# A change to a kernel

A Trainium2 kernel in Tile. Each change is traced through the code before it is run; then its result is given, and at the end why.

## The inputs

The reference program's inputs, by name, type and shape:

~~~text
x: float32 [4, 512, 288]
cond_1152: float32 [4, 288]
L0_cond_P: float32 [288, 64]
L0_cond_W: float32 [2016, 288]
L0_cond_b: float32 [2016]
L1_cond_W_qkv: float32 [288, 864]
L1_cond_b_qkv: float32 [864]
L1_cond_W_proj: float32 [288, 288]
L1_cond_b_proj: float32 [288]
L1_cond_W_fc1: float32 [288, 1152]
L1_cond_b_fc1: float32 [1152]
L1_cond_W_fc2: float32 [1152, 288]
L1_cond_b_fc2: float32 [288]
L1_cond_W_ada: float32 [288, 1728]
L1_cond_b_ada: float32 [1728]
L2_cond_w_qkv: float32 [288, 864]
L2_cond_b_qkv: float32 [864]
L2_cond_w_proj: float32 [288, 288]
L2_cond_b_proj: float32 [288]
L2_cond_qn_g: float32 [18]
L2_cond_qn_b: float32 [18]
L2_cond_kn_g: float32 [18]
L2_cond_kn_b: float32 [18]
L2_cond_w1: float32 [288, 1152]
L2_cond_b1: float32 [1152]
L2_cond_w2: float32 [1152, 288]
L2_cond_b2: float32 [288]
L2_cond_w_ada: float32 [288, 1728]
L2_cond_b_ada: float32 [1728]
L3_cond_w_adaln: float32 [288, 1728]
L3_cond_b_adaln: float32 [1728]
L3_cond_w_qkv: float32 [288, 864]
L3_cond_b_qkv: float32 [864]
L3_cond_w_proj: float32 [288, 288]
L3_cond_b_proj: float32 [288]
L3_cond_w_gate: float32 [288, 4]
L3_cond_w1: float32 [4, 288, 1152]
L3_cond_b1: float32 [4, 1152]
L3_cond_w2: float32 [4, 1152, 288]
L3_cond_b2: float32 [4, 288]
~~~

## The kernel

This version passes the check below. Parts that the changes do not touch are left out, as marked.

~~~python
import itertools
from contextlib import ExitStack
import concourse.bass as bass
import concourse.tile as tile
from concourse import mybir
from concourse._compat import with_exitstack
from concourse.masks import make_identity
F32 = mybir.dt.float32
U32 = mybir.dt.uint32
AF = mybir.ActivationFunctionType
ALU = mybir.AluOpType
AX = mybir.AxisListType
PSUM = bass.MemoryType.PSUM
B, T, C = 4, 512, 288
NT = 4
KC, KP = 3, 96
KW, TAIL, STRIPS = 2, 32, 3
H, HD, HS = 16, 18, 32
VS = HD + 1
NG = 4
HP = 7
QP = HP * HD
# ... lines 23 to 26 left out
FF = 1152
NF = FF // 128
NE = 4
# ... lines 30 to 34 left out
TS = 256
TILES = (2 * B * T + NE * (TS - 1)) // TS
HI = B * T // 128
XW = KW * 128 + STRIPS * TAIL
DIAG = 1e-30
@with_exitstack
def cond_seq_kernel(ctx: ExitStack, tc: tile.TileContext, a: dict, out: bass.AP):
    nc = tc.nc
    pinned = [False]
# ... lines 44 to 54 left out
    dma = nc.sync.dma_start
    ctx.enter_context(nc.allow_non_contiguous_dma(reason="small vectors and padded heads"))
    const = ctx.enter_context(tc.tile_pool(name="const", bufs=1))
    wattn = ctx.enter_context(tc.tile_pool(name="wattn", bufs=2))
    wmlp = ctx.enter_context(tc.tile_pool(name="wmlp", bufs=1))
    work = ctx.enter_context(tc.tile_pool(name="work", bufs=2))
    mods = ctx.enter_context(tc.tile_pool(name="mods", bufs=1))
    ps = ctx.enter_context(tc.tile_pool(name="ps", bufs=2, space=PSUM))
    blocks = ctx.enter_context(ExitStack())
    fixed = blocks.enter_context(tc.tile_pool(name="fixed", bufs=1))
    def pmm(name):
        return ps.tile([128, 512], F32, tag="mm", name=name, bufs=3)
    def pbig(name):
        return ps.tile([128, 2, 512], F32, tag="big", name=name)
    def pacc(name):
        return ps.tile([128, 512], F32, tag="acc", name=name, bufs=1)
# ... lines 71 to 81 left out
    ident = const.tile([128, 128], F32, name="ident")
# ... lines 83 to 91 left out
    for base, mult in ((0, 1), (HD - 1, -1)):
        nc.gpsimd.affine_select(
            out=varsel, in_=varsel, compare_op=ALU.is_ge, fill=0.0, base=base,
            pattern=[[-mult * HD, HP], [0, HD]], channel_multiplier=mult,
# ... lines 96 to 100 left out
    hT = [const.tile([128, KW + 1, T], F32, name=f"hT{i}") for i in range(2)]
# ... lines 102 to 108 left out
    def load(t, src):
        tc.keep_in_program_order(dma(t, src))
    def load_features(t, src):
        load(t[:, 0:KW, :], src[0:KW * 128].rearrange("(k p) n -> p k n", p=128))
        for i in range(STRIPS):
            load(t[strip(i), KW, :], src[KW * 128:])
# ... lines 115 to 162 left out
    def load_mlp(l, w1, b1, w2, pool=None):
        w1, b1, w2 = (a[v] if isinstance(v, str) else v for v in (w1, b1, w2))
        pool = pool or wmlp
        t1 = pool.tile([128, KW + 1, FF], F32, tag="w1", name=f"w1_{l}")
# ... lines 167 to 169 left out
        t2 = pool.tile([128, NF, C], F32, tag="w2", name=f"w2_{l}")
# ... lines 171 to 178 left out
    rows = ctx.enter_context(tc.tile_pool(name="rows", bufs=1, space=bass.MemoryType.DRAM))
# ... lines 180 to 182 left out
    xtab = rows.tile([B * T, XW + C], F32, name="xtab")
    mrow = rows.tile([3, B, C], F32, name="mrow")
# ... lines 185 to 220 left out
    def load_ada(n):
# ... lines 222 to 224 left out
        cols = slice(n % 2 * 3 * C, (n % 2 + 1) * 3 * C)
        load(wa[0:KP], a[w][:, cols].rearrange("(k p) n -> p k n", p=KP))
        load(wa[KP:KP + 1, KC - 1, :], row(a[bias][cols]))
    def borrow(i, name, p, n):
        shape, tag = (([128, KW + 1, FF], "w1"), ([128, NF, C], "w2"))[i]
        t = wmlp.tile(shape, F32, tag=tag, name=name)
        return t.rearrange("p k n -> p (k n)")[0:p, 0:n]
# ... lines 232 to 280 left out
    with tc.tile_pool(name="l0", bufs=1) as l0, tc.tile_pool(name="l0w", bufs=2) as l0w, \
            tc.tile_pool(name="scratch", bufs=1, space=bass.MemoryType.DRAM) as scratch:
        X = l0.tile([D, 2 * D], F32, name="X")
# ... lines 284 to 297 left out
        nc.gpsimd.affine_select(out=minus, in_=minus, compare_op=ALU.is_gt, fill=0.0, base=0,
                                pattern=[[-1, D]], channel_multiplier=1)
# ... lines 300 to 328 left out
        def skew_and_exp():
# ... lines 330 to 374 left out
            nc.gpsimd.affine_select(out=up, in_=up, compare_op=ALU.is_gt, fill=0.0, base=0,
                                    pattern=[[0, B], [1, D]], channel_multiplier=-1)
# ... lines 377 to 455 left out
        pinned[0] = True
        main, fills, side = skew_and_exp(), clear(), itertools.chain(project_P(), first_modulations())
# ... lines 458 to 474 left out
        for _ in main:
            pass
        for _ in side:
# ... lines 478 to 480 left out
        norm, sign4 = dg[:, 0:1], dg[:, 1:2]
# ... lines 482 to 495 left out
    def rotate(n):
# ... lines 497 to 510 left out
        for j in range(NT):
            ps = pmm(f"p_xr{2 * n}_{j}"), pacc(f"p_xr{2 * n + 1}_{j}")
# ... lines 513 to 519 left out
    NB, LOOK = 3 * B, 10
    def normalize(l, part, b, after=None):
        xn = []
        mv = work.tile([128, NT, 2], F32, tag="mv", name=f"mv{l}_{part}_{b}")
        for j in range(NT):
            while after is not None and (after, j) not in done:
                yield False
            s6 = work.tile([128, 6], F32, tag="s6", name=f"s6_{l}_{part}_{b}_{j}", bufs=4)
            vector.bn_stats(s6, x[b][:, j, :])
            vector.bn_aggr(mv[:, j, :], s6)
            yield True
        r = work.tile([128, 2, NT], F32, tag="rstd", name=f"rstd{l}_{part}_{b}")
        y, t, var = r[:, 0, :], r[:, 1, :], mv[:, :, 1]
        scalar.activation(y, var, AF.Ln, bias=eps6)
        scalar.activation(y, y, AF.Exp, scale=-0.5)
        yield True
        vector.scalar_tensor_tensor(t, var, 1e-6, y, ALU.add, ALU.mult)
        vector.tensor_mul(t, t, y)
        vector.tensor_scalar(t, t, -0.5, 1.5, ALU.mult, ALU.add)
        vector.tensor_mul(y, y, t)
        yield True
        for j in range(NT):
            t = work.tile([128, C], F32, tag="xn", name=f"xn{l}_{part}_{b}_{j}", bufs=8)
            vector.tensor_scalar(t, x[b][:, j, :], mv[:, j, 0:1], y[:, j:j + 1], ALU.subtract, ALU.mult)
            xn.append(t)
            yield True
        XN[l, part, b] = xn
    XN, done = {}, set()
    def layernorm(l, part, b, dst, norm):
        for _ in norm:
            pass
        for _ in to_featT(dst, b, XN.pop((l, part, b)), modT[l][:, 2 * part + 1], modT[l][:, 2 * part], 2 + part):
            yield 0.6
    def to_tokens(l, part, b, rows):
        p = pmm(f"p_gate{l}_{part}_{b}")
        r = (2 * l + part) * B + b
        matmul(p[:, :C], ident[:6 * B, r:r + 1].to_broadcast([6 * B, 128]), rows, start=True, stop=True)
        return p
    def gate(l, part, b):
        p = to_tokens(l, part, b, grow)
        t = work.tile([128, C], F32, tag="gate", name=f"gate{l}_{part}_{b}")
        scalar.copy(t, p[:, :C])
        return t
    def add_gated(l, part, b, j, src, g):
        t = work.tile([128, C], F32, tag="gated", name=f"gated{l}_{part}_{b}_{j}", bufs=3)
        vector.tensor_mul(t, src, g)
        nc.gpsimd.tensor_add(x[b][:, j, :], x[b][:, j, :], t)
    def hidden(pool, tag, bufs, l, b, h, w1, b1, func, between=lambda: None):
        gs = []
        for f0 in range(0, NF, 3):
            p = pbig(f"p_h{l}_{b}_{f0}")
            p = [p[:, 0, :], p[:, 1, :], pmm(f"p_h{l}_{b}_{f0 + 2}")]
            cols = [slice((f0 + i) * 128, (f0 + i + 1) * 128) for i in range(3)]
            for i in range(3):
                for k in range(KW):
                    matmul(p[i], w1[:, k, cols[i]], h[:, k, :], start=(k == 0), stop=False)
            for i in range(3):
                matmul(p[i], w1[strip(i), KW, cols[i]], h[strip(i), KW, :], start=False, stop=True)
            for i in range(3):
                f = f0 + i
                if f % 2 == 0:
                    t = pool.tile([128, 2, T], F32, tag=tag, name=f"hid{l}_{b}_{f}", bufs=bufs)
                scalar.activation(t[:, f % 2, :], p[i], func, bias=b1[:, f:f + 1])
                gs.append(t[:, f % 2, :])
            if f0 == 0:
                between()
        return gs
    def mlp_out(l, b, j, gs, w2):
        p = pmm(f"p_y{l}_{b}_{j}")
        for f in range(NF):
            matmul(p[:, :C], gs[f][:, j * 128:(j + 1) * 128], w2[:, f, :], start=(f == 0), stop=(f == NF - 1))
        return p[:, :C]
    def expert_tile(w):
        t1, t2, t3, t4 = 0, (KW + 1) * FF, (KW + 1) * FF + NF * C, (KW + 1) * FF + NF * C + NF
        return (w[:, t1:t2].rearrange("p (k n) -> p k n", n=FF), w[:, t2:t3].rearrange("p (f c) -> p f c", c=C),
                w[:, t3:t4], w[:, t4:])
    def fill_table(part):
        e, part = divmod(part, 2)
        t1, t2, t3, t4 = expert_tile(etab[e * 128:(e + 1) * 128])
        w1 = a["L3_cond_w1"][e]
        if part == 0:
            for k in range(KW):
                load(t1[:, k], w1[k * 128:(k + 1) * 128])
            for i in range(128 // TAIL):
                load(t1[strip(i), KW], w1[KW * 128:])
        else:
# ... lines 606 to 611 stand in the diff
        def head_norms():
            for n, name in enumerate(("n_g", "n_b")):
                r = at.tile([1, 2, HD], F32, tag="r18", name=f"r{name}")
                for s, w in enumerate(("L2_cond_q", "L2_cond_k")):
                    load(r[:, s, :], row(a[w + name]))
                nc.gpsimd.tensor_scalar_mul(r[:, 0, :], r[:, 0, :], SCALE)
                t = at.tile([128, 2, T], F32, tag="e", name=f"rr{name}", bufs=6)[0:1].rearrange("p s n -> p (s n)")[:, 0:QK]
                for s in range(2):
                    nc.gpsimd.tensor_copy(t[:, s * C:(s + 1) * C].rearrange("p (h d) -> p h d", d=HD),
                                          r[:, s:s + 1, :].to_broadcast([1, H, HD]))
                gains.append(to_columns(f"q{name}", t))
        def project(n, norm):
            l, b = divmod(n, B)
            wqk, wv = WA[l][:2]
            h = hT[0]
            yield from layernorm(l, 0, b, h, norm)
            qd = scratch.tile([2 * H, HD, T], F32, tag="qd", name=f"qd{n}")
            flat = qd.rearrange("h d t -> (h d) t")
            def qk_job(m):
                w = min(QP, QK - m * QP)
                cols = slice(m * QP, m * QP + w)
                p = pmm(f"p_qk{n}_{m}")
                def evict():
                    bias = QB[l][0:w, m:m + 1]
                    t = at.tile([QP, T], F32, tag="stage", name=f"stage{n}_{m}", bufs=3)[0:w]
                    if l != 1:
                        scalar.activation(t, p[0:w], AF.Identity, bias=bias, scale=scol[0:w, m:m + 1])
                    else:
                        tmp = at.tile([128, 2, T], F32, tag="e", name=f"tmp{n}_{m}", bufs=6)
                        sq, rs = tmp[0:w, 0, :], tmp[0:w, 1, :]
                        scalar.activation(sq, p[0:w], AF.Square, bias=bias)
                        vector.tensor_scalar(t, p[0:w], bias, None, ALU.add)
                        yield 0.0
                        pv = pmm(f"p_var{n}_{m}")
                        matmul(pv[0:w], varsel.rearrange("p h d -> p (h d)")[0:w, 0:w], sq, start=True, stop=True)
                        scalar.activation(rs, pv[0:w], AF.Ln, bias=eps5[0:w])
                        scalar.activation(rs, rs, AF.Exp, scale=-0.5)
                        yield 0.86
                        vector.scalar_tensor_tensor(t, t, gains[0][0:w, m:m + 1], rs, ALU.mult, ALU.mult)
                        nc.gpsimd.tensor_scalar(t, t, gains[1][0:w, m:m + 1], None, ALU.add)
                    dma(flat[cols], t)
                return p[0:w], 0.86, lambda k, r: (wqk[r, k, cols], h[r, k, :]), evict
            def v_job(j):
                p = pmm(f"p_v{n}_{j}")
                def evict():
                    vector.tensor_copy(V[n % 2][:, j, :, 0:HD], p[:, :C].rearrange("p (h d) -> p h d", d=HD))
                    yield from ()
                return p[:, :C], 0.49, lambda k, r: (h[r, k, j * 128:(j + 1) * 128], wv[r, k, :]), evict
            jobs = [(qk_job, m) for m in range(NQ)] + [(v_job, j) for j in range(NT)]
            for i in range(0, len(jobs), 2):
                pair = []
                for job, arg in jobs[i:i + 2]:
                    p, cost, operands, evict = job(arg)
                    for k in range(KW):
                        matmul(p, *operands(k, slice(0, 128)), start=(k == 0), stop=False)
                        yield cost
                    pair.append((p, operands, evict))
                for q, (p, operands, evict) in enumerate(pair):
                    matmul(p, *operands(KW, strip(q)), start=False, stop=True)
                later = [e for e in [evict() for p, operands, evict in pair] if next(e, None) is not None]
                yield 0.95
                for e in later:
                    yield from e
                if i <= NQ - 1 < i + 2:
                    src = qd.rearrange("(s g i) d t -> s i d g t", s=2, i=4)
                    for s, t in enumerate((Q[n % 2], K[n % 2])):
                        for q in range(4):
                            dma(t[q * HS:q * HS + HD], src[s, q])
                    dma(Q[n % 2].rearrange("(i r) g t -> i r (g t)", r=HS)[:, HD], zero_row)
                    there.add(n)
                    yield None
        def maxima(G, step):
            n, g = divmod(G, NG)
            j, hp = divmod(step, 2)
            p = pbig(f"p_s{G}_{step}")
            for i in range(2):
                r = slice((2 * hp + i) * HS, (2 * hp + i + 1) * HS)
                matmul(p[:, i, :], Q[n % 2][r, g, j * 128:(j + 1) * 128], K[n % 2][r, g, :], start=True, stop=True)
            vector.tensor_reduce(M[G % 2][:, j, 2 * hp:2 * hp + 2, HD:HD + 1], p, AX.X, ALU.max)
# ... lines 691 to 734 left out
        def finish(n, inverse):
# ... lines 736 to 738 left out
            gt = gate(l, 0, b)
            yield 0.5
            for j in range(NT):
                p = pmm(f"p_o{n}_{j}")
                for m in range(NO):
                    r = slice(0, QP if m < NO - 1 else LO + 1)
                    matmul(p[:, :C], oc[r, m, j * 128:(j + 1) * 128], WA[l][2][r, m, :],
                           start=(m == 0), stop=(m == NO - 1))
                add_gated(l, 0, b, j, p[:, :C], gt)
                done.add((n, j))
                yield 1.47
        def mlp(n):
# ... lines 751 to 755 left out
            gt = gate(l, 1, b)
            gs = hidden(at, "e", 6, l, b, hT[1], w1, b1, (AF.Gelu_apprx_tanh, AF.Gelu)[l], give_values)
            preload()
            for j in range(NT):
                add_gated(l, 1, b, j, mlp_out(l, b, j, gs, w2), gt)
        def attend(n, fill, total, norms):
            left = 0.0
            for step in range(8 * NG):
# ... lines 764 to 766 left out
                if ahead < NG * NB:
                    while ahead // NG not in there:
                        next(fill)
                    maxima(ahead, mstep)
                E.append(weigh(G, s))
                if s == 8 - 2 and G + 1 < NG * NB:
# ... lines 773 to 775 left out
                left += total / (8 * NG) + (0.5 if s % 2 else -0.5)
                next(norms, None)
                while left > 0:
                    cost = next(fill, "end")
# ... lines 780 to 782 left out
                if s % 2:
                    ready.append((G, s // 2))
            for _ in fill:
                pass
            for _ in norms:
                pass
        def give_values():
            if not ready:
                return
            G, c = ready.pop()
            if c == 0:
                PO[0] = pacc(f"p_av{G}")
            sum_values(G, PO[0], c, E[:2])
            del E[:2]
            if c == NT - 1:
                t = at.tile([128, T], F32, tag="o", name=f"o{G}", bufs=3)
                scalar.copy(t, PO[0])
                n, g = divmod(G, NG)
                if g == 0:
                    S[n] = (scratch.tile([H, T], F32, tag="sd", name=f"sd{n}"),
                            scratch.tile([H, HD, T], F32, tag="od", name=f"od{n}"))
                dma(S[n][0][4 * g:4 * g + 4, :], t.rearrange("(h r) c -> h r c", r=HS)[:, HD])
                for h in range(4):
                    dma(S[n][1][4 * g + h], t[h * HS:h * HS + HD])
        def at_steps(gen, order):
            for c in order:
                if c == "I":
                    next(gen, None)
                yield c == "I"
        def first_ready(gens):
            while gens:
                for g in list(gens):
                    did = next(g, None)
                    if did:
                        break
                    if did is None:
                        gens.remove(g)
                yield
        def until_none(gen):
            for cost in gen:
# ... lines 823 to 828 stand in the diff
        head_biases(0)
        norm = normalize(0, 0, 0)
        for _ in norm:
            pass
        norm1 = normalize(0, 0, 1)
        rest = rotate(1)
        sent = False
        for cost in project(0, norm):
            next(norm1, None)
            sent = sent or cost is None
            if sent and cost == 0.95:
                next(rest, None)
        norm = norm1
        for t in range(LOOK):
            maxima(*divmod(t, 8))
            if t == 8:
                take_maxima(0)
            next(norm, None)
            next(rest, None)
        for n in range(NB):
            l, b = divmod(n, B)
            last = n and divmod(n - 1, B)
            fill, side, total = [], [], 0.0
            if n == 1 or n == B + 1:
                WA.append(load_attn(l + 1, *(("L2_cond_w_qkv", "L2_cond_b_qkv", "L2_cond_w_proj", "L2_cond_b_proj"),
                                             ("L3_cond_w_qkv", "L3_cond_b_qkv", "L3_cond_w_proj", "L3_cond_b_proj"))[l]))
            if n == 2 or n == B + 2:
                if l == 0:
                    center_heads(1)
            if n + 1 < NB:
                new = project(n + 1, norm)
                fill.append(until_none(new))
                total += 15.3 + (4.5 if (n + 1) // B == 1 else 0.0)
            if n:
                inverse = invert(n - 1)
                side.append(at_steps(inverse, "..I..I.....III"))
                fill.append(finish(n - 1, inverse))
                total += 6.4
            if n + 1 < NB:
                fill.append(new)
                total += 5.7
            if n and last[0] < 2:
                norm2 = normalize(last[0], 1, last[1], n - 1)
# ... lines 872 to 877 stand in the diff
                projection_bias(0)
            if n + 2 < NB:
                norm = normalize((n + 2) // B, 0, (n + 2) % B)
                side.append(norm)
            if 2 <= n < 2 + 2 * NE:
                fill_table(n - 2)
            attend(n, itertools.chain(*fill), total, first_ready(side))
            if n == 2 or n == B + 2:
                projection_bias(l + 1)
                head_biases(l + 1)
                if l == 0:
                    head_norms()
            if n == 0:
                WM.append(load_mlp(0, "L1_cond_W_fc1", "L1_cond_b_fc1", "L1_cond_W_fc2"))
                nc.gpsimd.tensor_mul(gbias, gbias, grow)
            if 1 <= n <= 2 * B:
                mlp(n - 1)
# ... lines 895 to 1101 stand in the diff
        def gather_tokens(t):
            for h in range(2):
                g = XG[t, h] = pool2.tile([128, XW + C], F32, tag="xg", name=f"xg{t}_{h}", bufs=6)
                gather(g, xtab, idx[:, 2 * t + h:2 * t + h + 1])
        def gather_weights(t):
            W[t] = pool2.tile([128, etab.shape[1]], F32, tag="W", name=f"W{t}")
            gather(W[t], etab, widx[:, t:t + 1])
        def tokens_T(t):
            h = HT[t] = pool2.tile([128, KW + 1, TS], F32, tag="hTe", name=f"hTe{t}")
            p, q = pmm(f"p_te{t}"), pmm(f"p_tf{t}")
            for i in range(2):
                cols = slice(i * 128, (i + 1) * 128)
                for k in range(KW):
                    transpose(p[:, k * TS + i * 128:k * TS + (i + 1) * 128], XG[t, i][:, k * 128:(k + 1) * 128], ident)
# ... lines 1116 to 1122 stand in the diff
        tokens_T(0)
        for t in range(TILES):
            w1, w2, b1, b2 = expert_tile(W.pop(t))
            h = HT.pop(t)
            g = (borrow(0, f"hide{t}", 128, NF * TS).rearrange("p (f n) -> p f n", n=TS) if t % 2
                 else pool.tile([128, NF, TS], F32, tag="hid", name=f"hide{t}"))
            for f0 in range(0, NF, 3):
                p = pbig(f"p_he{t}_{f0}")
                p = [p[:, 0, :TS], p[:, 1, :TS], pmm(f"p_he{t}_{f0 + 2}")[:, :TS]]
                cols = [slice((f0 + i) * 128, (f0 + i + 1) * 128) for i in range(3)]
                for i in range(3):
                    for k in range(KW):
                        matmul(p[i], w1[:, k, cols[i]], h[:, k, :], start=(k == 0), stop=False)
                for i in range(3):
                    matmul(p[i], w1[strip(i), KW, cols[i]], h[strip(i), KW, :], start=False, stop=True)
                for i in range(3):
                    f = f0 + i
                    scalar.activation(g[:, f], p[i], AF.Gelu_apprx_tanh, bias=b1[:, f:f + 1])
            if t + 1 < TILES:
                tokens_T(t + 1)
            if t + 2 < TILES:
                gather_tokens(t + 2)
            ys = []
            for i in range(2):
                p = pmm(f"p_ye{t}_{i}")
                for f in range(NF):
                    matmul(p[:, :C], g[:, f, i * 128:(i + 1) * 128], w2[:, f, :], start=(f == 0), stop=(f == NF - 1))
                y = work.tile([128, C], F32, tag="gated", name=f"ye{t}_{i}", bufs=3)
                n = 2 * t + i
                vector.tensor_add(y, p[:, :C], b2)
                vector.scalar_tensor_tensor(y, y, wt[:, n:n + 1], XG.pop((t, i))[:, XW:], ALU.mult, ALU.mult)
                ys.append((y, n))
            if t + 2 < TILES:
                gather_weights(t + 2)
            for y, n in ys:
                tc.keep_in_program_order(nc.gpsimd.indirect_dma_start(
                    out_rows, bass.IndirectOffsetOnAxis(ap=idx[:, n:n + 1], axis=0), y, None, compute_op=ALU.add))
_INS = ['x', 'cond_1152', 'L0_cond_P', 'L0_cond_W', 'L0_cond_b',
# ... lines 1161 to 1166 left out
        'L3_cond_b_proj', 'L3_cond_w_gate', 'L3_cond_w1', 'L3_cond_b1', 'L3_cond_w2', 'L3_cond_b2']
_OUTS = [((4, 512, 288), 'float32')]
def kernel(**inputs):
# ... lines 1170 to 1172 left out
    from concourse import mybir as _mybir
    from concourse.bass_utils import run_bass_kernel_spmd as _run
    nc = _bacc.Bacc("TRN2", target_bir_lowering=False, num_devices=1)
    arrays, args = {}, {}
    for name in _INS:
        v = _np.ascontiguousarray(inputs[name])
        arrays[f"in_{name}_dram"] = v
        args[name] = nc.dram_tensor(f"in_{name}_dram", v.shape, _mybir.dt.from_np(v.dtype), kind="ExternalInput").ap()
    outs = []
    for i, (shape, dtype) in enumerate(_OUTS):
        dt = _mybir.dt.from_np(_np.dtype(dtype))
        outs.append(nc.dram_tensor(f"out_{i}_dram", shape, dt, kind="ExternalOutput").ap())
# ... lines 1185 to 1188 left out
~~~

## The check

Each version is built for the chip and then run in the instruction-level simulator with its race detector on. The run must end, and the outputs must be finite and agree with the reference within bounds. A version can fail by a data race, a semaphore race, a deadlock, NaN or inf, wrong values, a read of memory that it has not written, or a refusal by the build. The simulator fills memory that was never written with NaN and refuses most reads of bytes that still belong to an earlier tile. Tile gives a tile its slot at its first write; tiles of one tag take their slots in the order in which the code first writes them, while other ready work may be reordered; a deadlock over slots is found when the kernel is built.

## Change 1, to the kernel above

~~~diff
--- before.py
+++ after.py
@@ -606,6 +606,204 @@
             load(t2, a["L3_cond_w2"][e].rearrange("(f p) c -> p f c", p=128))
             load(t3, a["L3_cond_b1"][e].rearrange("(f p) -> p f", p=128))
             load(t4, row(a["L3_cond_b2"][e]).to_broadcast([128, C]))
+    def wide(t, shape):
+        return t.to_broadcast(shape)
+    R = {}
+    def prepare_routes():
+        arena, at = borrow(0, "arena", 128, (KW + 1) * FF), [0]
+        def tl(name, *dims):
+            n = 1
+            for d in dims:
+                n *= d
+            t = arena[:, at[0]:at[0] + n]
+            at[0] += n
+            names = [f"d{i}" for i in range(len(dims))]
+            if len(dims) > 1:
+                t = t.rearrange(f"p ({' '.join(names)}) -> p {' '.join(names)}", **{k: d for k, d in zip(names[1:], dims[1:])})
+            R[name] = t
+            return t
+        def iota(t, base, pattern, mult):
+            nc.gpsimd.iota(t, pattern=pattern, base=base, channel_multiplier=mult, allow_small_or_imprecise_dtypes=True)
+        wg = tl("wg", KW + 1, NE)
+        load(wg[:, 0:KW, :], a["L3_cond_w_gate"][0:KW * 128].rearrange("(k p) n -> p k n", p=128))
+        load(wg[0:TAIL, KW, :], a["L3_cond_w_gate"][KW * 128:])
+        iota(tl("iota128", 128), 0, [[1, 128]], 0)
+        t = tl("before", 128)
+        nc.gpsimd.memset(t, 1.0)
+        nc.gpsimd.affine_select(out=t, in_=t, compare_op=ALU.is_gt, fill=0.0, base=0,
+                                pattern=[[1, 128]], channel_multiplier=-1)
+        nc.gpsimd.memset(tl("all1", 128), 1.0)
+        iota(tl("back", B * NT), B * T - 1, [[-128, B * NT]], -1)
+        iota(tl("token4", B, NT, NE), 0, [[T, B], [1, NT], [0, NE]], NT)
+        steps = tl("steps", HI + 1)
+        iota(steps, 0, [[128, HI + 1]], 0)
+        lower = tl("lower", NE, NE)
+        nc.gpsimd.memset(lower, 0.0)
+        for e in range(1, NE):
+            nc.gpsimd.memset(lower[:, e, 0:e], 1.0)
+        own = tl("own", 2, NE)
+        nc.gpsimd.memset(own, 0.0)
+        for e in range(NE):
+            nc.gpsimd.memset(own[e * 32:(e + 1) * 32, 1, e:e + 1], 1.0)
+            if e:
+                nc.gpsimd.memset(own[e * 32:(e + 1) * 32, 0, 0:e], 1.0)
+        part = tl("part", 1)
+        iota(part, 0, [[0, 1]], 1)
+        ge = tl("ge7", 7)
+        fl = tl("fl", 2)
+        vector.tensor_scalar(ge, steps[:, 1:8], 0.125, part, ALU.mult, ALU.is_le)
+        vector.tensor_reduce(fl[:, 0:1], ge, AX.X, ALU.add)
+        vector.tensor_reduce(fl[:, 1:2], ge[:, 1::2], AX.X, ALU.add)
+        high, isw, isid, last, isid3, room = (tl(n, 1) for n in ("high", "isw", "isid", "last", "isid3", "room"))
+        vector.scalar_tensor_tensor(high, fl[:, 0:1], -16.0, part, ALU.mult, ALU.add)
+        vector.scalar_tensor_tensor(isw, fl[:, 1:2], -2.0, fl[:, 0:1], ALU.mult, ALU.add)
+        vector.tensor_scalar(isid, isw, -1.0, 1.0, ALU.mult, ALU.add)
+        vector.tensor_scalar(last, fl[:, 1:2], NE - 1.0, None, ALU.is_equal)
+        vector.tensor_mul(isid3, isid, last)
+        vector.scalar_tensor_tensor(room, last, -1000.0, high, ALU.mult, ALU.add)
+        nc.gpsimd.memset(tl("count", B * NT + 1, NE)[:, 0:1], 0.0)
+        tl("table", 128)
+        for name, dims in (("mods", (2, C)), ("gt", (NT, NE, NE)), ("gte", (NT, NE, NE)), ("lg", (NT, NE)),
+                           ("rank", (NT, NE)), ("m", (NT, NE)), ("mx", (NT, 1)), ("pos", (NT * NE,)),
+                           ("above", (NT * NE, HI + 1)), ("lo", (NT * NE,)), ("hw", (NT * NE, 2, HI))):
+            tl(name, *dims)
+        for b in range(B):
+            load(xtab[b * T:(b + 1) * T, XW:], mrow[2, b:b + 1].to_broadcast([T, C]))
+    def load_mods(b):
+        for i in range(2):
+            load(R["mods"][:, i], mrow[i, b:b + 1].to_broadcast([128, C]))
+        nc.gpsimd.tensor_scalar_add(R["mods"][:, 1], R["mods"][:, 1], 1.0)
+    def route(b):
+        l, n16, h = 2, NT * NE, hT[1]
+        xn = XN.pop((l, 1, b))
+        shift, scale = R["mods"][:, 0], R["mods"][:, 1]
+        for j in range(NT):
+            vector.tensor_mul(xn[j], xn[j], scale)
+            (nc.gpsimd if b < B - 1 else vector).tensor_add(xn[j], xn[j], shift)
+            rows_j = xtab[b * T:(b + 1) * T].rearrange("(p j) c -> p j c", j=NT)[:, j]
+            dma(rows_j[:, 0:C], xn[j])
+            dma(rows_j[:, C:XW].rearrange("p (i t) -> p i t", t=TAIL),
+                wide(xn[j][:, C - TAIL:].rearrange("p (o t) -> p o t", o=1), [128, STRIPS - 1, TAIL]))
+            yield 0.6
+        for k in range(KW + 1):
+            p = pmm(f"p_r{b}_{k}")
+            w = 128 if k < KW else TAIL
+            for j in range(NT):
+                transpose(p[:w, j * 128:(j + 1) * 128], xn[j][:, k * 128:k * 128 + w], ident)
+            scalar.copy(h[:w, k], p[:w])
+            yield 0.6
+        load(out[b].rearrange("(p j) c -> p j c", j=NT), x[b])
+        yield 0.6
+        p = pmm(f"p_logit{b}")
+        for j in range(NT):
+            for k in range(KW + 1):
+                r = slice(0, 128 if k < KW else TAIL)
+                matmul(p[:, j * NE:(j + 1) * NE], h[r, k, j * 128:(j + 1) * 128], R["wg"][r, k, :],
+                       start=(k == 0), stop=(k == KW))
+            if j % 2:
+                yield 1.6
+        lg, rank, m, gt, ge, mx = (R[n] for n in ("lg", "rank", "m", "gt", "gte", "mx"))
+        vector.tensor_copy(lg.rearrange("p j e -> p (j e)"), p[:, :n16])
+        S4 = [128, NT, NE, NE]
+        other, mine = wide(lg.rearrange("p j (o e) -> p j o e", o=1), S4), wide(lg.rearrange("p j (e o) -> p j e o", o=1), S4)
+        vector.tensor_tensor(gt, other, mine, ALU.is_gt)
+        vector.tensor_tensor(ge, other, mine, ALU.is_ge)
+        vector.tensor_mul(ge, ge, wide(R["lower"].rearrange("p (o e) f -> p o e f", o=1), S4))
+        yield 0.6
+        vector.tensor_tensor(gt, gt, ge, ALU.max)
+        vector.tensor_reduce(rank.rearrange("p j (e o) -> p j e o", o=1), gt, AX.X, ALU.add)
+        vector.tensor_scalar(m, rank, 1.5, None, ALU.is_lt)
+        count = R["count"]
+        for j in range(NT):
+            n = b * NT + j
+            vector.tensor_add(count[:, n + 1], count[:, n], m[:, j])
+        yield 0.6
+        p = pmm(f"p_pos{b}")
+        matmul(p[:, :n16], R["before"], m.rearrange("p j e -> p (j e)"), start=True, stop=False)
+        matmul(p[:, :n16], R["all1"], count[:, b * NT:(b + 1) * NT].rearrange("p j e -> p (j e)"), start=False, stop=True)
+        pos, above, lo, hw, steps = (R[n] for n in ("pos", "above", "lo", "hw", "steps"))
+        vector.scalar_tensor_tensor(pos.rearrange("p (j e) -> p j e", e=NE), rank, 1.5,
+                                    wide(R["back"][:, b * NT:(b + 1) * NT].rearrange("p (j o) -> p j o", o=1), [128, NT, NE]),
+                                    ALU.is_gt, ALU.mult)
+        vector.tensor_reduce(mx, lg, AX.X, ALU.max)
+        vector.tensor_sub(lg, lg, wide(mx, [128, NT, NE]))
+        scalar.activation(lg, lg, AF.Exp)
+        yield 0.6
+        vector.tensor_add(pos, pos, p[:, :n16])
+        vector.tensor_tensor(above, wide(pos.rearrange("p (n o) -> p n o", o=1), [128, n16, HI + 1]),
+                             wide(steps.rearrange("p (o k) -> p o k", o=1), [128, n16, HI + 1]), ALU.is_ge)
+        vector.tensor_reduce(lo.rearrange("p (n o) -> p n o", o=1), above[:, :, 1:], AX.X, ALU.add)
+        vector.scalar_tensor_tensor(lo, lo, -128.0, pos, ALU.mult, ALU.add)
+        yield 0.6
+        low = borrow(1, f"low{b}", 128, n16 * 128).rearrange("p (n k) -> p n k", k=128)
+        for j in range(NT):
+            q = slice(j * NE, (j + 1) * NE)
+            vector.tensor_tensor(low[:, q], wide(lo[:, q].rearrange("p (n o) -> p n o", o=1), [128, NE, 128]),
+                                 wide(R["iota128"].rearrange("p (o k) -> p o k", o=1), [128, NE, 128]), ALU.is_equal)
+            yield 0.6
+        vector.tensor_mul(lg, lg, m)
+        vector.tensor_reduce(mx, lg, AX.X, ALU.add)
+        vector.reciprocal(mx, mx)
+        vector.tensor_mul(lg, lg, wide(mx, [128, NT, NE]))
+        yield 0.6
+        vector.tensor_sub(hw[:, :, 1], above[:, :, 0:HI], above[:, :, 1:])
+        vector.tensor_mul(hw[:, :, 0], hw[:, :, 1],
+                          wide(R["token4"][:, b].rearrange("p j (e o) -> p (j e) o", o=1), [128, n16, HI]))
+        vector.tensor_mul(hw[:, :, 1], hw[:, :, 1], wide(lg.rearrange("p j (e o) -> p (j e) o", o=1), [128, n16, HI]))
+        yield 0.6
+        p = pmm(f"p_T{b}")
+        for j in range(NT):
+            for e in range(NE):
+                q = j * NE + e
+                matmul(p[e * 32:(e + 1) * 32, 0:128], hw[:, q].rearrange("p s k -> p (s k)"), low[:, q],
+                       start=(j == 0), stop=(j == NT - 1))
+        yield 2.0
+        table = R["table"]
+        if b:
+            vector.tensor_add(table, table, p[:, 0:128])
+        else:
+            vector.tensor_copy(table, p[:, 0:128])
+        yield 0.3
+    def place(idx, wt, widx):
+        own, steps, iota128, lower = (R[n] for n in ("own", "steps", "iota128", "lower"))
+        def tl(shape, name):
+            return work.tile(shape, F32, tag="xn", name=name, bufs=8)
+        small = tl([128, C], "places")
+        tot, tiles, base, et = small[:, 0:4], small[:, 4:8], small[:, 8:12], small[:, 12:12 + TILES]
+        full = small[:, 32:60].rearrange("p (e k) -> p e k", e=NE)
+        two = small[:, 60:68].rearrange("p (s e) -> p s e", e=NE)
+        mine, t0, t1, t2 = (small[:, a:b] for a, b in ((68, 70), (70, 71), (71, 72), (72, 73)))
+        low3 = small[:, 80:96].rearrange("p (e f) -> p e f", e=NE)
+        past = small[:, 96:96 + 3 * TILES].rearrange("p (t e) -> p t e", e=NE - 1)
+        p = pmm("p_tot")
+        matmul(p[:, :NE], R["all1"], R["count"][:, B * NT], start=True, stop=True)
+        vector.tensor_copy(tot, p[:, :NE])
+        vector.tensor_tensor(full, wide(tot.rearrange("p (e o) -> p e o", o=1), [128, NE, 7]),
+                             wide(steps[:, 2:16:2].rearrange("p (o k) -> p o k", o=1), [128, NE, 7]), ALU.is_gt)
+        vector.tensor_reduce(tiles.rearrange("p (e o) -> p e o", o=1), full, AX.X, ALU.add)
+        vector.tensor_scalar(tiles, tiles, 1.0, None, ALU.add)
+        vector.tensor_mul(two, own, wide(tiles.rearrange("p (o e) -> p o e", o=1), [128, 2, NE]))
+        vector.tensor_reduce(mine.rearrange("p (s o) -> p s o", o=1), two, AX.X, ALU.add)
+        vector.scalar_tensor_tensor(t0, mine[:, 0:1], 2.0, R["high"], ALU.mult, ALU.add)
+        vector.scalar_tensor_tensor(t1, mine[:, 1:2], 2.0, R["room"], ALU.mult, ALU.is_le)
+        vector.scalar_tensor_tensor(t0, t1, 1000.0, t0, ALU.mult, ALU.add)
+        vector.tensor_scalar(t2, t0, float(HI), None, ALU.add)
+        ns = 2 * TILES
+        sel = tl([128, C], "sel")[:, 0:3 * ns].rearrange("p (s n) -> p s n", n=ns)
+        for i, (t, w) in enumerate(((t0, "isid"), (t0, "isw"), (t2, "isid3"))):
+            vector.tensor_scalar(sel[:, i], iota128[:, 0:ns], t, R[w], ALU.is_equal, ALU.mult)
+        vector.tensor_add(sel[:, 0], sel[:, 0], sel[:, 2])
+        p = pmm("p_sel")
+        matmul(p[:, 0:2 * ns], R["table"], sel[:, 0:2].rearrange("p s n -> p (s n)"), start=True, stop=True)
+        vector.tensor_scalar(idx, p[:, 0:ns], 0.25, None, ALU.add)
+        scalar.copy(wt, p[:, ns:2 * ns])
+        vector.tensor_mul(low3, lower, wide(tiles.rearrange("p (o e) -> p o e", o=1), [128, NE, NE]))
+        vector.tensor_reduce(base.rearrange("p (e o) -> p e o", o=1), low3, AX.X, ALU.add)
+        vector.tensor_tensor(past, wide(iota128[:, 0:TILES].rearrange("p (t o) -> p t o", o=1), [128, TILES, NE - 1]),
+                             wide(base[:, 1:].rearrange("p (o e) -> p o e", o=1), [128, TILES, NE - 1]), ALU.is_ge)
+        vector.tensor_reduce(et.rearrange("p (t o) -> p t o", o=1), past, AX.X, ALU.add)
+        vector.tensor_scalar(et, et, 128.0, R["part"], ALU.mult, ALU.add)
+        vector.tensor_scalar(widx, et, 0.25, None, ALU.add)
     with tc.tile_pool(name="attn", bufs=2) as at, \
             tc.tile_pool(name="sums", bufs=2, space=bass.MemoryType.DRAM) as scratch:
         gains = []
@@ -823,6 +1021,11 @@
                 if cost is None:
                     return
                 yield cost
+        def routed(norm, b):
+            load_mods(b)
+            for _ in norm:
+                pass
+            yield from route(b)
         E, ready, PO, S, there = [], [], [None], {}, set()
         for _ in rotate(0):
             pass
@@ -872,6 +1075,13 @@
                 side.append(norm2)
                 fill.append(layernorm(last[0], 1, last[1], hT[1], norm2))
                 total += 1.8
+            if n == NB - 3:
+                prepare_routes()
+            for r in {NB - 2: (0,), NB - 1: (1, 2)}.get(n, ()):
+                norm2 = normalize(2, 1, r, 2 * B + r)
+                side.append(norm2)
+                fill.append(routed(norm2, r))
+                total += 18.0
             if n == 0:
                 fill.append(modulations(range(2, 6)))
                 total += 7.2
@@ -895,207 +1105,25 @@
             if n == B:
                 WM.append(load_mlp(1, "L2_cond_w1", "L2_cond_b1", "L2_cond_w2"))
         give_values()
+        load_mods(B - 1)
+        norm = normalize(2, 1, B - 1, NB - 1)
         for _ in finish(NB - 1, invert(NB - 1)):
+            next(norm, None)
+        for _ in norm:
+            pass
+        for _ in route(B - 1):
             pass
         pinned[0] = False
     blocks.close()
-    l = 2
     with tc.tile_pool(name="moe", bufs=1) as pool, tc.tile_pool(name="moe2", bufs=2) as pool2:
-        def tl(shape, name, dtype=F32):
-            return pool.tile(shape, dtype, name=name)
-        def wide(t, shape):
-            return t.to_broadcast(shape)
-        def iota(t, base, pattern, mult):
-            nc.gpsimd.iota(t, pattern=pattern, base=base, channel_multiplier=mult, allow_small_or_imprecise_dtypes=True)
-        wg = tl([128, KW + 1, NE], "wg")
-        load_features(wg, a["L3_cond_w_gate"])
+        idx = pool.tile([128, 2 * TILES], U32, name="idx")
+        wt = pool.tile([128, 2 * TILES], F32, name="wt")
+        widx = pool.tile([128, TILES], U32, name="widx")
         W = {0: pool2.tile([128, etab.shape[1]], F32, tag="W", name="W0")}
         load(W[0], etab[0:128])
-        iota128 = tl([128, 128], "iota128")
-        iota(iota128, 0, [[1, 128]], 0)
-        before = tl([128, 128], "before")
-        nc.gpsimd.memset(before, 1.0)
-        nc.gpsimd.affine_select(out=before, in_=before, compare_op=ALU.is_gt, fill=0.0, base=0,
-                                pattern=[[1, 128]], channel_multiplier=-1)
-        all1 = tl([128, 128], "all1")
-        nc.gpsimd.memset(all1, 1.0)
-        back = tl([128, B * NT], "back")
-        iota(back, B * T - 1, [[-128, B * NT]], -1)
-        token = tl([128, B, NT], "token")
-        iota(token, 0, [[T, B], [1, NT]], NT)
-        steps = tl([128, HI + 1], "steps")
-        iota(steps, 0, [[128, HI + 1]], 0)
-        lower = tl([128, NE, NE], "lower")
-        nc.gpsimd.memset(lower, 0.0)
-        for e in range(1, NE):
-            nc.gpsimd.memset(lower[:, e, 0:e], 1.0)
-        own = tl([128, 2, NE], "own")
-        nc.gpsimd.memset(own, 0.0)
-        for e in range(NE):
-            nc.gpsimd.memset(own[e * 32:(e + 1) * 32, 1, e:e + 1], 1.0)
-            if e:
-                nc.gpsimd.memset(own[e * 32:(e + 1) * 32, 0, 0:e], 1.0)
-        part = tl([128, 1], "part")
-        iota(part, 0, [[0, 1]], 1)
-        ge = tl([128, 7], "ge")
-        fl = tl([128, 8], "fl")
-        nc.vector.tensor_scalar(ge, steps[:, 1:8], 0.125, part, ALU.mult, ALU.is_le)
-        nc.vector.tensor_reduce(fl[:, 0:1], ge, AX.X, ALU.add)
-        nc.vector.tensor_reduce(fl[:, 1:2], ge[:, 1::2], AX.X, ALU.add)
-        high, isw, isid, last_e, isid3, room = (fl[:, i:i + 1] for i in range(2, 8))
-        nc.vector.scalar_tensor_tensor(high, fl[:, 0:1], -16.0, part, ALU.mult, ALU.add)
-        nc.vector.scalar_tensor_tensor(isw, fl[:, 1:2], -2.0, fl[:, 0:1], ALU.mult, ALU.add)
-        nc.vector.tensor_scalar(isid, isw, -1.0, 1.0, ALU.mult, ALU.add)
-        nc.vector.tensor_scalar(last_e, fl[:, 1:2], NE - 1.0, None, ALU.is_equal)
-        nc.vector.tensor_mul(isid3, isid, last_e)
-        nc.vector.scalar_tensor_tensor(room, last_e, -1000.0, high, ALU.mult, ALU.add)
-        for b in range(B):
-            load(xtab[b * T:(b + 1) * T, XW:], mrow[2, b:b + 1].to_broadcast([T, C]))
+        pinned[0] = True
+        place(idx, wt, widx)
         out_rows = out.rearrange("b t c -> (b t) c")
-        count = tl([128, B * NT + 1, NE], "count")
-        nc.gpsimd.memset(count[:, 0:1], 0.0)
-        table = tl([128, 128], "table")
-        def route(b):
-            mods2 = [pool2.tile([128, C], F32, tag=t, name=f"{t}{b}") for t in ("shift", "scale")]
-            for i, t in enumerate(mods2):
-                load(t, mrow[i, b:b + 1].to_broadcast([128, C]))
-            nc.gpsimd.tensor_scalar_add(mods2[1], mods2[1], 1.0)
-            for _ in normalize(l, 1, b):
-                pass
-            load(out[b].rearrange("(p j) c -> p j c", j=NT), x[b])
-            xn = XN.pop((l, 1, b))
-            h = hT[b % 2]
-            ps = pbig(f"p_t{b}"), pmm(f"p_tt{b}")
-            for j in range(NT):
-                xm = pool2.tile([128, XW + C], F32, tag="xg", name=f"xm{b}_{j}", bufs=6)[:, 0:XW]
-                vector.tensor_mul(xm[:, 0:C], xn[j], mods2[1])
-                nc.gpsimd.tensor_add(xm[:, 0:C], xm[:, 0:C], mods2[0])
-                nc.gpsimd.tensor_copy(xm[:, C:].rearrange("p (i t) -> p i t", t=TAIL),
-                                      wide(xm[:, C - TAIL:C].rearrange("p (o t) -> p o t", o=1), [128, STRIPS - 1, TAIL]))
-                dma(xtab[b * T:(b + 1) * T].rearrange("(p j) c -> p j c", j=NT)[:, j, 0:XW], xm)
-                cols = slice(j * 128, (j + 1) * 128)
-                for k in range(KW):
-                    transpose(ps[0][:, k, cols], xm[:, k * 128:(k + 1) * 128], ident)
-                transpose(ps[1][:TAIL, cols], xm[:, KW * 128:C], ident)
-            scalar.copy(h[:, 0:KW], ps[0])
-            vector.tensor_copy(h[:TAIL, KW], ps[1][:TAIL])
-            p = pacc(f"p_logit{b}")
-            for j in range(NT):
-                for k in range(KW + 1):
-                    r = slice(0, 128 if k < KW else TAIL)
-                    matmul(p[:, j * NE:(j + 1) * NE], h[r, k, j * 128:(j + 1) * 128], wg[r, k, :],
-                           start=(k == 0), stop=(k == KW))
-            lg = pool2.tile([128, NT, NE], F32, tag="lg", name=f"lg{b}")
-            vector.tensor_copy(lg.rearrange("p j e -> p (j e)"), p[:, :NT * NE])
-            S4 = [128, NT, NE, NE]
-            other, mine = wide(lg.rearrange("p j (o e) -> p j o e", o=1), S4), wide(lg.rearrange("p j (e o) -> p j e o", o=1), S4)
-            gt, ge = (pool2.tile(S4, F32, tag=t, name=f"{t}{b}") for t in ("gt", "gte"))
-            vector.tensor_tensor(gt, other, mine, ALU.is_gt)
-            vector.tensor_tensor(ge, other, mine, ALU.is_ge)
-            vector.tensor_mul(ge, ge, wide(lower.rearrange("p (o e) f -> p o e f", o=1), S4))
-            vector.tensor_tensor(gt, gt, ge, ALU.max)
-            rank = pool2.tile([128, NT, NE, 1], F32, tag="rank", name=f"rank{b}")
-            vector.tensor_reduce(rank, gt, AX.X, ALU.add)
-            rank = rank.rearrange("p j e o -> p j (e o)")
-            m = pool2.tile([128, NT, NE], F32, tag="m", name=f"m{b}")
-            vector.tensor_scalar(m, rank, 1.5, None, ALU.is_lt)
-            for j in range(NT):
-                n = b * NT + j
-                vector.tensor_add(count[:, n + 1], count[:, n], m[:, j])
-            p = pacc(f"p_pos{b}")
-            matmul(p[:, :NT * NE], before, m.rearrange("p j e -> p (j e)"), start=True, stop=False)
-            matmul(p[:, :NT * NE], all1, count[:, b * NT:(b + 1) * NT].rearrange("p j e -> p (j e)"), start=False, stop=True)
-            pos = pool2.tile([128, NT, NE], F32, tag="pos", name=f"pos{b}")
-            vector.scalar_tensor_tensor(pos, rank, 1.5, wide(back[:, b * NT:(b + 1) * NT].rearrange("p (j o) -> p j o", o=1),
-                                                             [128, NT, NE]), ALU.is_gt, ALU.mult)
-            pos = pos.rearrange("p j e -> p (j e)")
-            vector.tensor_add(pos, pos, p[:, :NT * NE])
-            n16 = NT * NE
-            above = pool2.tile([128, n16, HI + 1], F32, tag="above", name=f"above{b}")
-            vector.tensor_tensor(above, wide(pos.rearrange("p (n o) -> p n o", o=1), [128, n16, HI + 1]),
-                                 wide(steps.rearrange("p (o k) -> p o k", o=1), [128, n16, HI + 1]), ALU.is_ge)
-            lo = pool2.tile([128, n16, 1], F32, tag="lo", name=f"lo{b}")
-            vector.tensor_reduce(lo, above[:, :, 1:], AX.X, ALU.add)
-            lo = lo.rearrange("p n o -> p (n o)")
-            vector.scalar_tensor_tensor(lo, lo, -128.0, pos, ALU.mult, ALU.add)
-            low = borrow(1, f"low{b}", 128, n16 * 128).rearrange("p (n k) -> p n k", k=128)
-            for j in range(NT):
-                q = slice(j * NE, (j + 1) * NE)
-                vector.tensor_tensor(low[:, q], wide(lo[:, q].rearrange("p (n o) -> p n o", o=1), [128, NE, 128]),
-                                     wide(iota128.rearrange("p (o k) -> p o k", o=1), [128, NE, 128]), ALU.is_equal)
-            mx = pool2.tile([128, NT, 1], F32, tag="mx", name=f"mx{b}")
-            vector.tensor_reduce(mx, lg, AX.X, ALU.max)
-            vector.tensor_sub(lg, lg, wide(mx, [128, NT, NE]))
-            scalar.activation(lg, lg, AF.Exp)
-            vector.tensor_mul(lg, lg, m)
-            vector.tensor_reduce(mx, lg, AX.X, ALU.add)
-            vector.reciprocal(mx, mx)
-            vector.tensor_mul(lg, lg, wide(mx, [128, NT, NE]))
-            hw = pool2.tile([128, n16, 2, HI], F32, tag="hw", name=f"hw{b}")
-            vector.tensor_sub(hw[:, :, 1], above[:, :, 0:HI], above[:, :, 1:])
-            vector.tensor_mul(hw[:, :, 0], hw[:, :, 1], TOK(b))
-            vector.tensor_mul(hw[:, :, 1], hw[:, :, 1], wide(lg.rearrange("p j (e o) -> p (j e) o", o=1), [128, n16, HI]))
-            p = pacc(f"p_T{b}")
-            for j in range(NT):
-                for e in range(NE):
-                    q = j * NE + e
-                    matmul(p[e * 32:(e + 1) * 32, 0:128], hw[:, q].rearrange("p s k -> p (s k)"), low[:, q],
-                           start=(j == 0), stop=(j == NT - 1))
-            if b:
-                vector.tensor_add(table, table, p[:, 0:128])
-            else:
-                vector.tensor_copy(table, p[:, 0:128])
-        token4 = tl([128, B * NT, NE], "token4")
-        nc.gpsimd.tensor_copy(token4, wide(token.rearrange("p b (j o) -> p (b j) o", o=1), [128, B * NT, NE]))
-        def TOK(b):
-            return wide(token4[:, b * NT:(b + 1) * NT].rearrange("p j (e o) -> p (j e) o", o=1), [128, NT * NE, HI])
-        for b in range(B):
-            route(b)
-        p = pmm("p_tot")
-        matmul(p[:, :NE], all1, count[:, B * NT], start=True, stop=True)
-        tot = tl([128, NE], "tot")
-        vector.tensor_copy(tot, p[:, :NE])
-        full = tl([128, NE, 7], "full")
-        vector.tensor_tensor(full, wide(tot.rearrange("p (e o) -> p e o", o=1), [128, NE, 7]),
-                             wide(steps[:, 2:16:2].rearrange("p (o k) -> p o k", o=1), [128, NE, 7]), ALU.is_gt)
-        tiles = tl([128, NE, 1], "tiles")
-        vector.tensor_reduce(tiles, full, AX.X, ALU.add)
-        tiles = tiles.rearrange("p e o -> p (e o)")
-        vector.tensor_scalar(tiles, tiles, 1.0, None, ALU.add)
-        two = tl([128, 2, NE], "two")
-        vector.tensor_mul(two, own, wide(tiles.rearrange("p (o e) -> p o e", o=1), [128, 2, NE]))
-        mine = tl([128, 2, 1], "mine")
-        vector.tensor_reduce(mine, two, AX.X, ALU.add)
-        target = tl([128, 4], "target")
-        t0, t1, t2 = (target[:, i:i + 1] for i in range(3))
-        vector.scalar_tensor_tensor(t0, mine[:, 0], 2.0, high, ALU.mult, ALU.add)
-        vector.scalar_tensor_tensor(t1, mine[:, 1], 2.0, room, ALU.mult, ALU.is_le)
-        vector.scalar_tensor_tensor(t0, t1, 1000.0, t0, ALU.mult, ALU.add)
-        vector.tensor_scalar(t2, t0, float(HI), None, ALU.add)
-        ns = 2 * TILES
-        sel = tl([128, 3, ns], "sel")
-        for i, (t, w) in enumerate(((t0, isid), (t0, isw), (t2, isid3))):
-            vector.tensor_scalar(sel[:, i], iota128[:, 0:ns], t, w, ALU.is_equal, ALU.mult)
-        vector.tensor_add(sel[:, 0], sel[:, 0], sel[:, 2])
-        p = pmm("p_sel")
-        matmul(p[:, 0:2 * ns], table, sel[:, 0:2].rearrange("p s n -> p (s n)"), start=True, stop=True)
-        idx = tl([128, ns], "idx", U32)
-        vector.tensor_scalar(idx, p[:, 0:ns], 0.25, None, ALU.add)
-        wt = tl([128, ns], "wt")
-        scalar.copy(wt, p[:, ns:2 * ns])
-        low3 = tl([128, NE, NE], "low3")
-        vector.tensor_mul(low3, lower, wide(tiles.rearrange("p (o e) -> p o e", o=1), [128, NE, NE]))
-        base = tl([128, NE, 1], "base")
-        vector.tensor_reduce(base, low3, AX.X, ALU.add)
-        past = tl([128, TILES, NE - 1], "past")
-        vector.tensor_tensor(past, wide(iota128[:, 0:TILES].rearrange("p (t o) -> p t o", o=1), [128, TILES, NE - 1]),
-                             wide(base[:, 1:].rearrange("p e o -> p o e"), [128, TILES, NE - 1]), ALU.is_ge)
-        et = tl([128, TILES, 1], "et")
-        vector.tensor_reduce(et, past, AX.X, ALU.add)
-        et = et.rearrange("p t o -> p (t o)")
-        vector.tensor_scalar(et, et, 128.0, part, ALU.mult, ALU.add)
-        widx = tl([128, TILES], "widx", U32)
-        vector.tensor_scalar(widx, et, 0.25, None, ALU.add)
         gather = lambda t, tab, i: tc.keep_in_program_order(nc.gpsimd.indirect_dma_start(
             t, None, tab, bass.IndirectOffsetOnAxis(ap=i, axis=0)))
         XG, HT = {}, {}
@@ -1116,7 +1144,6 @@
                 transpose(q[:XW - KW * 128, cols], XG[t, i][:, KW * 128:XW], ident)
             vector.tensor_copy(h[:, 0:KW].rearrange("p k n -> p (k n)"), p)
             scalar.copy(h[:XW - KW * 128, KW], q[:XW - KW * 128, :TS])
-        pinned[0] = True
         gather_tokens(0)
         gather_weights(1)
         gather_tokens(1)
~~~

### Trace

1. The hunks in order:
- Hunk 1 adds `wide`, `R`, `prepare_routes`, `load_mods`, `route` and `place`. They touch wmlp tags "w1" (arena) and "w2" (`low{b}`), work tag "xn", PSUM tag "mm", `hT[1]`, `xtab` and `out`.
- Hunk 2 adds the generator `routed`.
- Hunk 3 calls `prepare_routes` at n = 9, queues route 0 at n = 10 and queues routes 1 and 2 at n = 11.
- Hunk 4 runs route 3 around `finish(11, ...)` and drops the old MoE tables and route. It creates `idx`, `wt` and `widx`, then calls `place` with `pinned[0] = True`.
- Hunk 5 removes the later `pinned[0] = True`.

2. Does the arena fit? `borrow(0, "arena", 128, (KW + 1) * FF)` gives 3*1152 = 3456 floats. The running sum is: wg 12, iota128 140, before 268, all1 396, back 412, token4 476, steps 493 (HI = 16), lower 509, own 517, part 518, ge7 525, fl 527, six singles 533, count (17*4) 601, table 729, mods 1305, gt 1369, gte 1433, lg 1449, rank 1465, m 1481, mx 1485, pos 1501, above (16*17) 1773, lo 1789, hw (16*2*16) 2301. It fits with no overlap. `low` needs 2048 of 2592 floats.

3. Who holds "w1" and "w2" (bufs=1) at n = 9? `WM.append(load_mlp(1, ...))` comes at n = 4, and `if 1 <= n <= 2 * B: mlp(n - 1)` ends with mlp(7) at n = 8. The arena's first writes are emitted at n = 9, after every reader of those weights. The next "w1" tile is `hide1`, emitted after `place` has made the last read of `R`. `low0` to `low3` are each read by p_T before the next is written. The left-out lines could borrow too, but between n = 4 and 8 the slots are full, and nothing printed but the arena, `low{b}` and the `hide` tiles borrows afterwards. No cycle over these tags appears.

4. Can a `normalize` wait for ever inside `routed`, whose `for _ in norm` would spin on `yield False`?
- Route 0 waits on (8, j), which finish(8) sets during attend(9).
- Route 1 waits on (9, j), set during attend(10).
- Route 2 waits on (10, j). At n = 11 the fill order is finish(10), routed 1, routed 2, so `done.add((n, j))` has run.
- Route 3 waits on (11, j). `next(norm, None)` may return False during finish(11), and the drain follows it.

All four terminate.

5. Do the "xn" slots (8) suffice? At n = 10, four tiles for project(11) are live, made at n = 9, and norm2 for route 0 makes four more, giving 8. Project(11) pops its four at its start, and routed(0) drains inside attend(10). At n = 11 the two norms make 8. `first_ready` reaches the second only when the first is exhausted, because the first never yields False. Route 3's four are emitted after routes 1 and 2 have made their last reads, and `places` and `sel` come after that. No tile waits for a reader emitted behind it. "mv" and "rstd" have two buffers and the norms run one after another.

6. PSUM: `p_logit`, `p_pos` and `p_T` moved from `pacc` to `pmm` (3 slots), and each is held over a yield. Could attention code in between want three "mm" tiles first? A route holds one at a time, while `project` holds a pair over its yields in the same loop. In the fill chain, finish and its `inverse` precede the route. `maxima` uses `pbig` and `give_values` uses `pacc`. `weigh` and `take_maxima` are left out, so this rests on the smaller hold.

7. Accumulation bits: p_logit opens its j groups one after another. The Trainium skill's PSUM page says a first matmul clears bits, not data, so finished columns survive. p_T interleaves four groups over e, but each writes its own 32 partitions, and that page calls groups in different quadrants independent. `hw[:, q]` has 2*16 = 32 columns, which matches. p_pos is one group of two matmuls, and its read comes after `stop=True`.

8. Transposes: for k = 0 and 1, w = 128. For k = 2, columns 256:288 go to `p[:32]`, and `scalar.copy(h[:w, k], p[:w])` writes exactly the rows the logit matmul reads with `r = slice(0, TAIL)`. `wg[0:TAIL, KW, :]` is loaded and its remaining rows are never read. `hT[1]` was last used by mlp(7), and projections use `hT[0]`.

9. xtab rows: XW = 256+96 = 352. Columns 0:288 come from xn, and 288:352 are two copies of the last 32 through a broadcast source, [128, 2, 32] on both sides. The DMA page allows a source to repeat. The gate columns 352: come from `mrow` at n = 9. The writer of `mrow` is left out, but no printed later line writes it, and `modulations(range(2, 6))` ran at n = 0. The ranges are disjoint.

10. Values. `token4` is T*b + j + 4p, the old token formula. `count` step n+1 adds to n, and routes run 0, 1, 2, 3, so route 1 reads entry 4 written by route 0. `count[:, 0:1]` is memset, and `table` is copied at b = 0 and added afterwards. Exp moved ahead of the `pos` add, `above`, `lo` and `low`, but the arithmetic is unchanged. `pos` receives its masked term before `p[:, :n16]` is added. `above` is computed after that and used in the later hw step before any next route.

11. Shared scratch: `R["mods"]` is single. `load_mods(2)` is emitted when routed 2 starts, after route 1's reads, and `load_mods(3)` after attend(11). These are tracked tile accesses, so Tile orders the overwrite. The same holds for lg, rank and m.

12. `place`: TILES = 5116//256 = 19. In `small`, et is 12:31, full 32:60, two 60:68, mine 68:70, t0 to t2 70:73, low3 80:96 and past 96:153, all disjoint and under 288. `sel` needs 3*38 = 114. GpSimd operands in the new code are all in SBUF, and the PSUM reads go through vector or scalar with one PSUM input each. Partition starts of `own` are multiples of 32.

13. Final state of `out[b]`: `load(out[b]..., x[b])` for b = 0 comes after finish(8), for b = 1 after finish(9), for b = 2 after finish(10), and for b = 3 after finish(11). The scatter adds come later on the same DRAM tensor. Pools: no "attn" growth is added, and the MoE pools lose their tables. Names used after the removal (`idx`, `wt`, `widx`, `out_rows`, `etab`) remain defined. `l`, `tl` and `iota` have no later printed use.

14. Weighing: no printed line leads to a fault. The riskiest new access is the arena laid over the MLP weights in "w1", closed by `if 1 <= n <= 2 * B:` against `if n == NB - 3:`. The residual risk is in the left-out attention helpers' use of the "mm" slots and in the unseen `mrow` writer. The forecast is a pass.

Verdict before the run: it passes the check (chance of passing: 80 in 100).

### Result

The version passed the check. It also gave the right result on a Trainium2 chip.

## Why change 1 passed

A near version deadlocked:

~~~text
DeadlockException: Deadlock detected!
Tile p_m45_10408 (needed by I-10409, InstMatmult from kernel.py::50) is waiting for a slot of tag 'mm' of pool 'ps' (bufs=3); all of that tag's slots are held by p_r1_0_10385, p_r1_1_10386, p_r1_2_10387.
If the tiles on a line above must be live at the same time, raise bufs= for their tag or give some of them another tag.
  line 1213, in kernel: with _tile.TileContext(nc) as tc:
~~~

From that version to this one:

~~~diff
--- before.py
+++ after.py
@@ -664,5 +664,5 @@
         nc.gpsimd.memset(tl("count", B * NT + 1, NE)[:, 0:1], 0.0)
         tl("table", 128)
-        for name, dims in (("mods", (2, C)), ("xm", (2, XW)), ("gt", (NT, NE, NE)), ("gte", (NT, NE, NE)), ("lg", (NT, NE)),
+        for name, dims in (("mods", (2, C)), ("gt", (NT, NE, NE)), ("gte", (NT, NE, NE)), ("lg", (NT, NE)),
                            ("rank", (NT, NE)), ("m", (NT, NE)), ("mx", (NT, 1)), ("pos", (NT * NE,)),
                            ("above", (NT * NE, HI + 1)), ("lo", (NT * NE,)), ("hw", (NT * NE, 2, HI))):
@@ -678,20 +678,19 @@
         xn = XN.pop((l, 1, b))
         shift, scale = R["mods"][:, 0], R["mods"][:, 1]
-        ps = pmm(f"p_r{b}_0"), pmm(f"p_r{b}_1"), pmm(f"p_r{b}_2")
         for j in range(NT):
-            xm = R["xm"][:, j % 2]
-            vector.tensor_mul(xm[:, 0:C], xn[j], scale)
-            (nc.gpsimd if b < B - 1 else vector).tensor_add(xm[:, 0:C], xm[:, 0:C], shift)
-            scalar.copy(xm[:, C:].rearrange("p (i t) -> p i t", t=TAIL),
-                        wide(xm[:, C - TAIL:C].rearrange("p (o t) -> p o t", o=1), [128, STRIPS - 1, TAIL]))
-            dma(xtab[b * T:(b + 1) * T].rearrange("(p j) c -> p j c", j=NT)[:, j, 0:XW], xm)
-            yield 0.6
-            for k in range(KW + 1):
-                w = 128 if k < KW else TAIL
-                transpose(ps[k][:w, j * 128:(j + 1) * 128], xm[:, k * 128:k * 128 + w], ident)
+            vector.tensor_mul(xn[j], xn[j], scale)
+            (nc.gpsimd if b < B - 1 else vector).tensor_add(xn[j], xn[j], shift)
+            rows_j = xtab[b * T:(b + 1) * T].rearrange("(p j) c -> p j c", j=NT)[:, j]
+            dma(rows_j[:, 0:C], xn[j])
+            dma(rows_j[:, C:XW].rearrange("p (i t) -> p i t", t=TAIL),
+                wide(xn[j][:, C - TAIL:].rearrange("p (o t) -> p o t", o=1), [128, STRIPS - 1, TAIL]))
             yield 0.6
         for k in range(KW + 1):
+            p = pmm(f"p_r{b}_{k}")
             w = 128 if k < KW else TAIL
-            scalar.copy(h[:w, k], ps[k][:w])
+            for j in range(NT):
+                transpose(p[:w, j * 128:(j + 1) * 128], xn[j][:, k * 128:k * 128 + w], ident)
+            scalar.copy(h[:w, k], p[:w])
+            yield 0.6
         load(out[b].rearrange("(p j) c -> p j c", j=NT), x[b])
         yield 0.6
~~~

The easiest place to break was tag `mm` (`bufs=3`), because route generators are now interleaved with attention through `fill.append(routed(norm2, r))`. In `route`, `p = pmm(f"p_r{b}_{k}")` stands inside the k loop. Its four transposes and `scalar.copy(h[:w, k], p[:w])` follow with no `yield` between them, so each tile is filled and read before any other code is emitted. The later tiles `p_logit`, `p_pos` and `p_T` do span a `yield`, but one at a time.

The near version took `p_r{b}_0`, `p_r{b}_1` and `p_r{b}_2` together, wrote all three in every trip over j and read them only after the last trip, with yields between. The message says the same: `p_m45` waits while `p_r1_0`, `p_r1_1` and `p_r1_2` hold all three slots. `p_m45` is likely an attention tile of the unprinted `take_maxima`, emitted at one of those yields, ahead of the copies that free the slots.

The deciding rule: all slots of a tag were held while another tile needed one, and the copies that free the slots had to wait behind it. The changed lines remove that hold. The xtab store now reads `xn[j]` directly, so the transposes can wait until all four tiles are ready. The near version gives no program, and this version also ran correctly on the chip.

The trace in hindsight. The forecast was right. Step 6 decided it: it asked whether another tile could need `mm` while a route holds its own, and counted one held route tile. It did not mention that each `p_r` tile is written and copied without a `yield`, the fact that the near version lacked. Step 6 rested partly on the left-out `weigh` and `take_maxima`, and step 9 on the unseen writer of `mrow`; the pass settles both doubts for this version.

To carry over. When a PSUM-using routine becomes a generator interleaved with other work, count the tiles of each tag that it holds across every `yield`, and add what the other code may ask for there, against `bufs`.
